# Query/key stacking moved from a DRAM round trip to direct SBUF-to-SBUF DMAs, and the two input buffers merged into one three-slot ring

A Trainium2 kernel in raw Bass, reviewed for correctness before it was run.

## The reference

~~~python
import numpy as np
import jax
import jax.numpy as jnp
def _softmax(x, axis=-1):
    return jax.nn.softmax(x, axis=axis)
def _gelu(x):
    return jax.nn.gelu(x, approximate=True)
def _silu(x):
    return jax.nn.silu(x)
def _sigmoid(x):
    return jax.nn.sigmoid(x)
def _layernorm(x, axis=-1, eps=1e-05):
    m = jnp.mean(x, axis=axis, keepdims=True)
    v = jnp.var(x, axis=axis, keepdims=True)
    return (x - m) / jnp.sqrt(v + eps)
def _scatter_add(tgt, idx, src, axis=0):
    return tgt.at[idx].add(src)
def _segment_sum(src, seg, n):
    return jax.ops.segment_sum(src, seg, n)
kernel_name = 'mk_seq_preln_d1_jaxref_r4_e22d92'
def setup_inputs(seed: int=0):
    np.random.seed(seed)
    _w = jnp.asarray
    def _L0_attn_setup():
        import jax, jax.numpy as jnp
        import numpy as np
        NUM_HEADS = 16
        EMBED_DIM = 256
        def _linear_attention(x, Wq, bq, Wk, bk, Wv, bv, Wo, bo):
            B, S, D = x.shape
            H = NUM_HEADS
            hd = D // H
            v = (x @ Wv + bv).reshape(B, S, H, hd)
            q = (x @ Wq + bq).reshape(B, S, H, hd)
            k = (x @ Wk + bk).reshape(B, S, H, hd)
            q = jax.nn.elu(q) + 1.0
            k = jax.nn.elu(k) + 1.0
            qT = q.transpose(1, 0, 2, 3)
            kT = k.transpose(1, 0, 2, 3)
            vT = v.transpose(1, 0, 2, 3)
            s0 = jnp.zeros((B, H, hd, hd), dtype=x.dtype)
            z0 = jnp.zeros((B, H, hd), dtype=x.dtype)
            def step(carry, qkv):
                s, z = carry
                q_i, k_i, v_i = qkv
                s = s + jnp.einsum('bhd,bhm->bhdm', k_i, v_i)
                z = z + k_i
                qs = jnp.einsum('bhd,bhdm->bhm', q_i, s)
                qz = jnp.einsum('bhd,bhd->bh', q_i, z)[..., None]
                return ((s, z), qs / (qz + 1e-06))
            (_, _), values = jax.lax.scan(step, (s0, z0), (qT, kT, vT))
            values = values.transpose(1, 0, 2, 3).reshape(B, S, D)
            return values @ Wo + bo
        key = jax.random.key(seed)
        ks = jax.random.split(key, 6)
        B, S, D = (4, 512, EMBED_DIM)
        sc = 1.0 / np.sqrt(D)
        return {'x': jax.random.normal(ks[0], (B, S, D), dtype=jnp.float32), 'mask': jnp.ones((B, S), dtype=jnp.int32), 'Wq': jax.random.normal(ks[1], (D, D), dtype=jnp.float32) * sc, 'bq': jnp.zeros((D,), dtype=jnp.float32), 'Wk': jax.random.normal(ks[2], (D, D), dtype=jnp.float32) * sc, 'bk': jnp.zeros((D,), dtype=jnp.float32), 'Wv': jax.random.normal(ks[3], (D, D), dtype=jnp.float32) * sc, 'bv': jnp.zeros((D,), dtype=jnp.float32), 'Wo': jax.random.normal(ks[4], (D, D), dtype=jnp.float32) * sc, 'bo': jnp.zeros((D,), dtype=jnp.float32)}
    _L0_attn_in = _L0_attn_setup()
    def _L0_ffn_setup():
        import jax, jax.numpy as jnp
        import numpy as np
        S, B, H, F, E, K = (512, 2, 256, 512, 8, 2)
        def _moe_forward(hidden_states, router_w, w1, b1, w2, b2):
            s, b, h = hidden_states.shape
            T = s * b
            x = hidden_states.reshape(T, h)
            logits = jnp.einsum('th,eh->te', x, router_w)
            topk_logits, topk_idx = jax.lax.top_k(logits, K)
            probs = jax.nn.softmax(topk_logits, axis=-1)
            combine = jnp.zeros((T, E), dtype=x.dtype)
            combine = combine.at[jnp.arange(T)[:, None], topk_idx].add(probs.astype(x.dtype))
            hmid = jnp.einsum('th,efh->etf', x, w1) + b1[:, None, :]
            hmid = jax.nn.gelu(hmid, approximate=False)
            y = jnp.einsum('etf,ehf->eth', hmid, w2) + b2[:, None, :]
            out = jnp.einsum('eth,te->th', y, combine)
            return out.reshape(s, b, h)
        key = jax.random.key(seed)
        ks = jax.random.split(key, 6)
        std = 0.02
        return {'hidden_states': jax.random.normal(ks[0], (S, B, H), dtype=jnp.float32), 'router_w': jax.random.normal(ks[1], (E, H), dtype=jnp.float32) * std, 'w1': jax.random.normal(ks[2], (E, F, H), dtype=jnp.float32) * (1.0 / np.sqrt(H)), 'b1': jnp.zeros((E, F), dtype=jnp.float32), 'w2': jax.random.normal(ks[3], (E, H, F), dtype=jnp.float32) * (1.0 / np.sqrt(F)), 'b2': jnp.zeros((E, H), dtype=jnp.float32)}
    _L0_ffn_in = _L0_ffn_setup()
    _d = {'L0_attn_x': _L0_attn_in['x'], 'L0_attn_mask': _L0_attn_in['mask'], 'L0_attn_Wq': _L0_attn_in['Wq'], 'L0_attn_bq': _L0_attn_in['bq'], 'L0_attn_Wk': _L0_attn_in['Wk'], 'L0_attn_bk': _L0_attn_in['bk'], 'L0_attn_Wv': _L0_attn_in['Wv'], 'L0_attn_bv': _L0_attn_in['bv'], 'L0_attn_Wo': _L0_attn_in['Wo'], 'L0_attn_bo': _L0_attn_in['bo'], 'L0_ffn_router_w': _L0_ffn_in['router_w'], 'L0_ffn_w1': _L0_ffn_in['w1'], 'L0_ffn_b1': _L0_ffn_in['b1'], 'L0_ffn_w2': _L0_ffn_in['w2'], 'L0_ffn_b2': _L0_ffn_in['b2']}
    _x0 = _d['L0_attn_x']
    _d['L0_attn_x'] = jax.random.normal(jax.random.fold_in(jax.random.key(seed), 1), (4, 2048, 256), dtype=_x0.dtype)
    del _x0
    return _d
def reference(L0_attn_x, L0_attn_mask, L0_attn_Wq, L0_attn_bq, L0_attn_Wk, L0_attn_bk, L0_attn_Wv, L0_attn_bv, L0_attn_Wo, L0_attn_bo, L0_ffn_router_w, L0_ffn_w1, L0_ffn_b1, L0_ffn_w2, L0_ffn_b2):
    def _L0_attn_ref(x, mask, Wq, bq, Wk, bk, Wv, bv, Wo, bo):
        import jax, jax.numpy as jnp
        import numpy as np
        NUM_HEADS = 16
        EMBED_DIM = 256
        def _linear_attention(x, Wq, bq, Wk, bk, Wv, bv, Wo, bo):
            B, S, D = x.shape
            H = NUM_HEADS
            hd = D // H
            v = (x @ Wv + bv).reshape(B, S, H, hd)
            q = (x @ Wq + bq).reshape(B, S, H, hd)
            k = (x @ Wk + bk).reshape(B, S, H, hd)
            q = jax.nn.elu(q) + 1.0
            k = jax.nn.elu(k) + 1.0
            qT = q.transpose(1, 0, 2, 3)
            kT = k.transpose(1, 0, 2, 3)
            vT = v.transpose(1, 0, 2, 3)
            s0 = jnp.zeros((B, H, hd, hd), dtype=x.dtype)
            z0 = jnp.zeros((B, H, hd), dtype=x.dtype)
            def step(carry, qkv):
                s, z = carry
                q_i, k_i, v_i = qkv
                s = s + jnp.einsum('bhd,bhm->bhdm', k_i, v_i)
                z = z + k_i
                qs = jnp.einsum('bhd,bhdm->bhm', q_i, s)
                qz = jnp.einsum('bhd,bhd->bh', q_i, z)[..., None]
                return ((s, z), qs / (qz + 1e-06))
            (_, _), values = jax.lax.scan(step, (s0, z0), (qT, kT, vT))
            values = values.transpose(1, 0, 2, 3).reshape(B, S, D)
            return values @ Wo + bo
        return _linear_attention(x, Wq, bq, Wk, bk, Wv, bv, Wo, bo)
    def _L0_ffn_ref(hidden_states, router_w, w1, b1, w2, b2):
        import jax, jax.numpy as jnp
        import numpy as np
        S, B, H, F, E, K = (512, 2, 256, 512, 8, 2)
        def _moe_forward(hidden_states, router_w, w1, b1, w2, b2):
            s, b, h = hidden_states.shape
            T = s * b
            x = hidden_states.reshape(T, h)
            logits = jnp.einsum('th,eh->te', x, router_w)
            topk_logits, topk_idx = jax.lax.top_k(logits, K)
            probs = jax.nn.softmax(topk_logits, axis=-1)
            combine = jnp.zeros((T, E), dtype=x.dtype)
            combine = combine.at[jnp.arange(T)[:, None], topk_idx].add(probs.astype(x.dtype))
            hmid = jnp.einsum('th,efh->etf', x, w1) + b1[:, None, :]
            hmid = jax.nn.gelu(hmid, approximate=False)
            y = jnp.einsum('etf,ehf->eth', hmid, w2) + b2[:, None, :]
            out = jnp.einsum('eth,te->th', y, combine)
            return out.reshape(s, b, h)
        return _moe_forward(hidden_states, router_w, w1, b1, w2, b2)
    x = L0_attn_x
    x = x + _L0_attn_ref(_layernorm(x, axis=-1), L0_attn_mask, L0_attn_Wq, L0_attn_bq, L0_attn_Wk, L0_attn_bk, L0_attn_Wv, L0_attn_bv, L0_attn_Wo, L0_attn_bo)
    x = x + _L0_ffn_ref(_layernorm(x, axis=-1), L0_ffn_router_w, L0_ffn_w1, L0_ffn_b1, L0_ffn_w2, L0_ffn_b2)
    return x
_drawn_inputs = setup_inputs
def setup_inputs(seed=0):
    import zlib
    import numpy as np
    out = dict(_drawn_inputs(seed))
    spreads = {'L0_attn_bq': (0.0, 1.462),
     'L0_attn_bk': (0.0, 2.0),
     'L0_attn_bv': (0.0, 0.1),
     'L0_attn_bo': (0.0, 0.1),
     'L0_ffn_b1': (0.0, 0.1),
     'L0_ffn_b2': (0.0, 0.1)}
    factors = {}
    for name, (base, spread) in spreads.items():
        noise = np.random.default_rng([zlib.crc32(name.encode()), seed]).standard_normal(out[name].shape)
        drawn = base * np.exp(spread * noise) if base else spread * noise
        out[name] = jnp.asarray(drawn.astype(out[name].dtype))
    for name, factor in factors.items():
        out[name] = (out[name] * factor).astype(out[name].dtype)
    return out
~~~

## The kernel before

This version passed the check below.

Parts that the change does not touch are left out, as marked.

~~~python
import math
from contextlib import ExitStack
import concourse.bass as bass
from concourse import mybir
F32, F16, BF16 = mybir.dt.float32, mybir.dt.float16, mybir.dt.bfloat16
I32, U32 = mybir.dt.int32, mybir.dt.uint32
ACT = mybir.ActivationFunctionType
ALU = mybir.AluOpType
AX = mybir.AxisListType
P = 128
B, S, D = 4, 2048, 256
H, HD = 16, 16
E, F = 8, 512
T = B * S
C = 128
STEPS = S // C
KC = D // P
VC = HD + 1
HC = H // KC
PAIRS = H // 2
STACK = 3 * 2 * HD
FC = F // P
MT = 256
CAP = T + MT
UNITS = (2 * T + E * (P - 1)) // P
FULL = 2 * T // MT
SINGLES = UNITS - 2 * FULL
SPLIT = (SINGLES + 1) // 2
NT = SPLIT + FULL
NS = SINGLES + FULL
DUMMY_UNITS = 4 * MT
DUMMY = E * CAP
ROWS = DUMMY + E * MT
ROW = D + 4
TOKEN, PROB1, PROB2, FIRST = range(D, ROW)
WS = 16.0
QS = 0.5
EPS = 1e-5
DEN_EPS = 1e-6 * QS * QS
C_IDENT, C_IOTA8, C_CAPS, C_TRI8, C_TILES = 0, 128, 136, 144, 208
C_POW, C_LN, C_PAD = 280, 284, 285
PADS = 2 * (E + 1)
C_TOKEN, C_END = C_PAD + PADS, C_PAD + PADS + STEPS * B
BR = 32
H_TRI, H_ONES, H_END = 0, 128, 256
B_IDENT, B_MASK, B_BLOCK, B_END = 0, P, P + C, P + C + KC * HC * VC
def constants():
    import numpy as np
    p = np.arange(P)
    f = np.zeros((P, C_END), np.float32)
    f[:, C_IDENT:C_IDENT + P] = np.eye(P)
    f[:, C_IOTA8:C_IOTA8 + E] = np.arange(E)
    f[:, C_CAPS:C_CAPS + E] = np.arange(E) * CAP
    f[:, C_TRI8:C_TRI8 + E * E] = (np.arange(E)[:, None] >= np.arange(E)).reshape(-1)
# ... lines 55 to 59 left out
    h = np.zeros((P, H_END), np.float16)
    h[:, H_TRI:H_TRI + P] = p[:, None] < p
    h[:, H_ONES:] = 1
    b = np.zeros((P, B_END), np.float32)
    b[:, B_IDENT:B_IDENT + P] = np.eye(P)
    b[:, B_MASK:B_MASK + C] = np.where(p[:, None] <= p, 0.0, -1e30)
    b[:, B_BLOCK:] = np.tile(np.repeat(p[:, None] // HD == np.arange(HC), VC, axis=1), (1, KC))
    return f, h, b
def build(nc, x, wqkvo, bqk, bv, bo, rw, w1, b1, w2, b2, cf, ch, cb, out):
    qk_dram = nc.dram_tensor("qk_parts", (2, 2, 4, P, B * C), F16, kind="Internal").ap()
    xg_dram = nc.dram_tensor("expert_in", (ROWS, ROW), F32, kind="Internal").ap()
    x_steps = x.rearrange("(b i p) d -> i p b d", b=B, p=C)
    out_steps = out[0:T].rearrange("(b i p) d -> i p b d", b=B, p=C)
    with ExitStack() as ctx:
        def sem(name):
            return ctx.enter_context(nc.semaphore(name))
        def sb(name, shape, dt, where=ctx):
            return where.enter_context(nc.sbuf_tensor(name, shape, dt))
        def ps(name):
            return ctx.enter_context(nc.psum_tensor(name, [P, 512], F32))
        w1s = sb("w1s", [P, 2, E * KC, F], F16)
        was = sb("was", [P, 2, 4, KC, D], F16)
        cfs = sb("cfs", [P, C_END], F32)
# ... lines 83 to 96 left out
        kf = sb("kf", [P, 2, B * C], F32, att)
        qkhl = sb("qkhl", [P, 2, 2 * KC, B * C], F16, att)
        bqks = sb("bqks", [P, 4], F32, att)
        negb = sb("negb", [P, 4], F32, att)
        linb = sb("linb", [P, 4], F32, att)
        bvs = sb("bvs", [P, D], F32, att)
        boh = sb("boh", [2 * BR, D], F16, att)
        rws = sb("rws", [P, KC, E], F32, att)
        w1raw = sb("w1raw", [P, F], F32, att)
        xs = sb("xs", [P, B, D], F32, att)
        xr = sb("xr", [P, 2, B, D], F32, att)
        st1 = sb("st1", [P, B, 6], F32, att)
        mv1 = sb("mv1", [P, B, 3], F32, att)
        ve1 = sb("ve1", [P, B], F32, att)
        rs1 = sb("rs1", [P, B], F32, att)
        sh1 = sb("sh1", [P, B], F32, att)
        st2 = sb("st2", [P, B, 6], F32, att)
        mv2 = sb("mv2", [P, B, 3], F32, att)
        ve2 = sb("ve2", [P, B], F32, att)
        rs2 = sb("rs2", [P, B], F32, att)
        xn = sb("xn", [P, B, D], F32, att)
        xT = sb("xT", [P, 2, KC, B * C], F16, att)
        et = sb("et", [P, 2, B * C], F32, att)
# ... lines 120 to 184 left out
        LOGITS, POS, COUNT = KC * C, KC * C + B * E, KC * C + 2 * B * E
# ... lines 186 to 188 left out
        CONSTS = 16 * 6
# ... lines 190 to 192 left out
        wsplit_hi = sem("wsplit_hi")
        wsplit_lo = sem("wsplit_lo")
        bias_prep = sem("bias_prep")
        ones_set = sem("ones_set")
        zero_set = sem("zero_set")
        qst_zero, zero_col, pow_set = sem("qst_zero"), sem("zero_col"), sem("pow_set")
        pads_set, pads_out, spare_out = sem("pads_set"), sem("pads_out"), sem("spare_out")
        x_in = sem("x_in")
        ln1_st, ln1_mv, ln1_ve, ln1_rs = sem("ln1_st"), sem("ln1_mv"), sem("ln1_ve"), sem("ln1_rs")
        ln1_sh = sem("ln1_sh")
        ln2_st, ln2_mv, ln2_ve, ln2_rs = sem("ln2_st"), sem("ln2_mv"), sem("ln2_ve"), sem("ln2_rs")
        xn_done, xr_in, bo_hi, bo_lo = sem("xn_done"), [sem("xr_in0"), sem("xr_in1")], sem("bo_hi"), sem("bo_lo")
        xT_ps, xT_hi, xT_lo = sem("xT_ps"), sem("xT_hi"), sem("xT_lo")
        qk_ps, qk_neg, qk_lin, qk_f = sem("qk_ps"), sem("qk_neg"), sem("qk_lin"), sem("qk_f")
        qk_hi, qk_lo, q_out, k_out = sem("qk_hi"), sem("qk_lo"), sem("q_out"), sem("k_out")
        stack_in = [sem("stack_in0"), sem("stack_in1")]
        v_ps, v_done, v_hi, v_lo = sem("v_ps"), sem("v_done"), sem("v_hi"), sem("v_lo")
        kn_ps, kn_done = sem("kn_ps"), sem("kn_done")
        sc_ps, sc_hi, sc_lo = sem("sc_ps"), sem("sc_hi"), sem("sc_lo")
        o_ps, den_add, den_rec, at_done = sem("o_ps"), sem("den_add"), sem("den_rec"), sem("at_done")
        u_ps, ut_done, state_new = sem("u_ps"), sem("ut_done"), sem("state_new")
        aT_ps, aT_hi, aT_lo, wo_ps = sem("aT_ps"), sem("aT_hi"), sem("aT_lo"), sem("wo_ps")
        x1_done, x1_out = sem("x1_done"), sem("x1_out")
        xn2_done, xn2T_ps, xn2T_done, lg_ps = sem("xn2_done"), sem("xn2T_ps"), sem("xn2T_done"), sem("lg_ps")
        rt = sem("rt")
# ... lines 218 to 222 left out
        TAB = 30
        RT = 11
        def front_of(j, c):
            return 2 * j + c, j + c // 2
        END = STEPS + 3
# ... lines 228 to 279 left out
        def added_of(j, c):
            return ADDED0 + 32 * (j + c // 2 + 1) - 16 * (c % 2 == 0)
        def feature_rows(m, par):
            return qf[:, par, m] if m < 2 else kf[:, m - 2]
        def carry_wait(engine):
            engine.sem_inc(passed[engine.engine], 1)
        block = ctx.enter_context(nc.Block())
        @block.sync
        def _(sp):
            sp.dma_start(xs[:], x_steps[0]).then_inc(x_in, 16)
            sp.dma_start(cfs[:], cf).then_inc(cf_in, 16)
            sp.dma_start(bqks[:], bqk).then_inc(consts_in, 16)
            sp.dma_start(chs[:], ch).then_inc(consts_in, 16)
            sp.dma_start(bvs[:], bv.partition_broadcast(P)).then_inc(consts_in, 16)
            sp.dma_start(bos[:], bo.partition_broadcast(P)).then_inc(consts_in, 16)
            sp.dma_start(rws[:], rw.rearrange("(k p) e -> p k e", p=P)).then_inc(consts_in, 16)
            sp.dma_start(b1s[:], b1).then_inc(consts_in, 16)
            sp.dma_start(w1raw[:], w1[:, 0:F]).then_inc(w1_in, 16)
            def body(j, c, front=True, back=True):
                i, _ = front_of(j, c)
                r, _ = front_of(j, c - 2)
                fr, ro, nx = front and real(j, c), real(j, c - 2), front and real(j, c + 1)
                lead = fr and c < 2
                if nx:
                    sp.wait_ge(xn_done, 4 * i + 4)
                    sp.dma_start(xs[:], x_steps[bass.ds(i + 1, 1)].rearrange("i p b d -> p (i b) d")).then_inc(x_in, 16)
                if ro:
                    sp.wait_ge(x1_done, 4 * r + 4)
                    sp.dma_start(out_steps[bass.ds(r, 1)].rearrange("i p b d -> p (i b) d"), x1[:]).then_inc(x1_out, 16)
                if fr:
                    par = c % 2
                    sp.dma_start(xr[:, par], x_steps[bass.ds(i, 1)].rearrange("i p b d -> p (i b) d")).then_inc(xr_in[par], 16)
                    rows = qk_dram[par].rearrange("t (h k) p n -> t h (k p) n", h=2)
                    def send(t, sent):
                        sp.wait_ge(qk_hi, 4 * i + 2 * t + 2)
                        sp.wait_ge(qk_lo, 4 * i + 2 * t + 2)
                        if c >= 2 and t == 0:
                            sp.wait_ge(stack_in[par], 144 * (j + c // 2))
                        sp.dma_start(qk_dram[par, t].rearrange("m p n -> p m n"), qkhl[:, t]).then_inc(sent, 16)
                    if lead:
                        send(0, q_out)
                        send(1, k_out)
                    for t, sent in enumerate((q_out, k_out)):
                        if not lead:
                            send(t, sent)
                        sp.wait_ge(sent, 16 * i + 16)
                        if t == 0 and c >= 2:
                            sp.wait_ge(sc_ps, 16 * (i - 1))
                        elif t == 0:
                            sp.wait_ge(wsplit_lo, 4)
                            sp.wait_ge(qst_zero, 2)
                        for part in range(3):
                            if t == 1:
                                src = rows[1, part // 2].rearrange("(a r) n -> r a n", r=2 * HD)
                                sp.dma_start(kst[2 * HD * part:2 * HD * (part + 1), par], src).then_inc(stack_in[par], 16)
                                continue
                            src = rows[0, part % 2].rearrange("(a e d) n -> e d a n", e=2, d=HD)
                            for e in range(2):
                                r0 = 2 * HD * part + HD * e
                                sp.dma_start(qst[r0:r0 + HD, par, :, e], src[e]).then_inc(stack_in[par], 16)
                if c == 1 and front:
                    sp.wait_ge(w1_lo, 1)
                    sp.dma_start(w1raw[:], w1[:, F:2 * F]).then_inc(w1_in, 16)
                if fr and nx and c > 0:
                    sp.wait_ge(w1_lo, i + 1)
                    sp.dma_start(w1raw[:], w1[:, bass.ds(i * F + F, F)]).then_inc(w1_in, 16)
                if c == 2:
                    sp.wait_ge(pads_set, 3)
                    for n in range(E):
# ... lines 349 to 357 left out
                if c == STEPS:
                    for n in range(W2Q):
                        sp.wait_ge(*((sc_ps, 16 * STEPS) if n < W2Q // 2 else (o_ps, 4 * STEPS)))
                        sp.dma_start(w2raw[:, n * W2E:(n + 1) * W2E].rearrange("p e f d -> p (e f d)"),
                                     w2[:, n * W2E * FC * D:(n + 1) * W2E * FC * D]).then_inc(w2_in[n], 16)
# ... lines 363 to 366 left out
            for e in range(E):
                row = sp.value_load(tails_i[0:1, e:e + 1], min_val=0, max_val=ROWS - MT)
                sp.dma_start(xg_dram[bass.ds(row, MT)].rearrange("(s p) d -> p s d", p=P), pads[:]).then_inc(tail_out, 16)
            sp.wait_ge(tab, TAB)
            def load(j, c):
# ... lines 372 to 384 left out
                for h, row in enumerate(rows):
                    part = xg[:, c % 2, h:h + 1] if is_split(j, c) else xg[:, c % 2]
                    sp.dma_start(part, xg_dram[bass.ds(row, size), :].rearrange("(s p) d -> p s d", p=P)).then_inc(xg_in[c % 2], 16)
            tiles(sp, load, 0)
        @block.tensor
        def _(pe):
# ... lines 391 to 397 left out
            def body(j, c, front=True, back=True):
# ... lines 399 to 406 left out
                def first_transposes():
                    if c >= 1:
                        pe.wait_ge(v_done, 2 * i)
                    for b in range(B):
                        pe.wait_ge(xn_done, 4 * i + b + 1)
                        for k in range(KC):
                            mm = nc.tensor.transpose(pF[k][:, b * C:(b + 1) * C], xn[:, b, k * P:(k + 1) * P], ident)
                            if b == B - 1:
                                mm.then_inc(xT_ps, 1)
                def x_transposes(k):
                    if k == 0:
                        pe.wait_ge(xn_done, 4 * i + 4)
                    if c >= 1:
                        pe.wait_ge(v_done, 2 * i - 1 + k)
# ... lines 421 to 423 left out
                def project(m):
# ... lines 425 to 430 left out
                    if c == 0 and m % 2 == 0:
                        pe.wait_ge(wsplit_lo, w + 1)
                    split3(pF[m % 2][:], lambda a, k: was[:, a, w, k, k0:k0 + P], lambda a, k: xT[:, a, k], KC,
                           ((0, 0), (1, 0), (0, 1)), (xT_lo, 2 * i + 2) if m == 0 else None).then_inc(qk_ps, 1)
                def values(n):
                    pe.wait_ge(qk_lin, 4 * i + 3 + n)
                    if c == 0 and n == 0:
                        pe.wait_ge(wsplit_lo, 3)
                    for b in (2 * n, 2 * n + 1):
                        mm = split3(pF[n][:, (b % 2) * D:(b % 2 + 1) * D], lambda a, k: xT[:, a, k, b * C:(b + 1) * C],
                                    lambda a, k: was[:, a, 2, k], KC)
                    mm.then_inc(v_ps, 1)
                def k_rows(n):
                    if n == 0:
                        pe.wait_ge(qk_f, 4 * s + 4)
                        if not first_s:
                            pe.wait_ge(ut_done, 4 * s)
                    else:
                        pe.wait_ge(kn_done, 2 * s + 1)
                    for b in (2 * n, 2 * n + 1):
                        for k in range(KC):
                            c0 = (b % 2) * D + k * P
                            mm = nc.tensor.transpose(pU[:, c0:c0 + P], kf[:, k, b * C:(b + 1) * C], ident)
                    mm.then_inc(kn_ps, 1)
                def scores(b, n):
                    g = 16 * s + 4 * b + n
                    if b == n == 0:
                        pe.wait_ge(stack_in[sp_], 144 * (j + (c - 1) // 2 + 1))
                    if not fr and b == 0 and n >= 2:
                        pe.wait_ge(v_done, min(2 * (c + 1), 2 * STEPS))
                    elif not (first_s and 4 * b + n < 2):
                        pe.wait_ge(sc_lo, g - 1 if fr or b == 0 else g - 3)
                    o = score_bank(fr, n)
                    nc.tensor.matmul(o[:], ident16, mask16, start=True, stop=False, skip_group_check=True)
                    for e in range(2):
                        pr = 2 * n + e
                        mm = nc.tensor.matmul(o[:, e * 2 * C:(e + 1) * 2 * C], kst[0:STACK, sp_, pr, b * C:(b + 1) * C],
                                              qst[0:STACK, sp_, pr, :, b * C:(b + 1) * C], start=False, stop=(e == 1),
                                              skip_group_check=True)
                    mm.then_inc(sc_ps, 1)
                def attend(b):
                    g = 4 * s + b
# ... lines 473 to 502 left out
                def out_project(s, b):
                    g = 4 * s + b
                    pe.wait_ge(aT_lo, g + 1)
                    if not (first_s and b == 0):
                        pe.wait_ge(x1_done, g)
                    if first_s and b == 0:
                        pe.wait_ge(bo_lo, 1)
                    nc.tensor.matmul(pA[:, D:2 * D], chs[0:2 * BR, H_ONES:H_ONES + P], boh[:], start=True, stop=False)
                    split3(pA[:, D:2 * D], lambda a, k: aT[:, a, k], lambda a, k: was[:, a, 3, k], KC, go_on=True).then_inc(wo_ps, 1)
                def route_transpose(b):
                    g = 4 * r + b
# ... lines 514 to 545 left out
                if c == 1 and not front:
                    pe.wait_ge(consts_in, CONSTS)
                    pe.wait_ge(wsplit_lo, 4)
                if bk:
                    scores(0, 0)
# ... lines 551 to 693 left out
        def _(act):
            raw = kst[:].bitcast(F32).rearrange("p a b c -> p (a b c)")[:, 0:4 * KC * D]
            act.dma_start(cbs[:], cb).then_inc(cb_in, 16)
            act.dma_start(raw.rearrange("p (w n) -> p w n", w=4 * KC),
                          wqkvo.rearrange("w (k p) n -> p (w k) n", p=P)).then_inc(raw_in, 16)
            def normalise(i, half, first=False):
                if half == 0:
                    act.wait_ge(x_in, 16 * i + 16)
                    act.wait_ge(ln1_sh, i + 1)
                    if not first:
                        act.wait_ge(xT_ps, 2 * i)
                for b in (2 * half, 2 * half + 1):
                    nc.scalar.activation(xn[:, b], xs[:, b], ACT.Identity, bias=sh1[:, b:b + 1], scale=rs1[:, b:b + 1]).then_inc(xn_done, 1)
            def weight_high(w):
                nc.scalar.activation(was[:, 0, w], raw.rearrange("p (w k n) -> p w k n", w=4, k=KC)[:, w], ACT.Copy,
                                     scale=WS).then_inc(wsplit_hi, 1)
            act.wait_ge(zero_col, 1)
            nc.scalar.activation(qst[:, 1].bitcast(F32).rearrange("p a b c -> p (a b c)"),
                                 st2[:, 0, 0:1].to_broadcast([P, PAIRS * B * C]), ACT.Identity).then_inc(qst_zero, 1)
            for half in range(2):
                normalise(0, half, first=True)
            act.wait_ge(raw_in, 16)
            weight_high(0)
            def body(j, c, front=True, back=True):
# ... lines 718 to 729 left out
                def score_hi(b, n):
                    g = 16 * s + 4 * b + n
                    act.wait_ge(sc_ps, g + 1)
                    if n == 0 and not (c == 1 and b < 2):
                        act.wait_ge(o_ps, 4 * s + b - 1)
# ... lines 735 to 740 left out
                def feature_in(m):
# ... lines 742 to 744 left out
                    e_, l_ = et[:, m % 2], lt[:, m % 2]
                    nc.scalar.activation(e_, pF[m % 2][:], ACT.Relu, bias=negb[:, m:m + 1], scale=-1.0 / WS).then_inc(qk_neg, 1)
                    nc.scalar.activation(l_, pF[m % 2][:], ACT.Relu, bias=linb[:, m:m + 1], scale=QS / WS).then_inc(qk_lin, 1)
                def feature_exp(m):
                    e_ = et[:, m % 2]
                    act.wait_ge(qk_neg, 8 * i + 2 * m + 1)
                    nc.scalar.activation(e_, e_, ACT.Exp, bias=cfs[:, C_LN:C_LN + 1], scale=-1.0).then_inc(qk_neg, 1)
                def feature(m):
                    feature_in(m)
                    feature_exp(m)
                def qk_high(m):
                    act.wait_ge(qk_f, 4 * i + m + 1)
                    if c >= 1:
                        act.wait_ge(q_out if m < 2 else k_out, 16 * i)
                    nc.scalar.activation(qkhl[:, m // 2, m % KC], feature_rows(m, par), ACT.Copy).then_inc(qk_hi, 1)
                def v_high(i=i):
                    par = 0 if c == 1 and front else c % 2
                    act.wait_ge(v_done, 2 * i + 2)
                    if c >= 2:
                        act.wait_ge(o_ps, 4 * (i - 1))
                    nc.scalar.activation(vhl[:, par, 0].rearrange("p b n -> p (b n)"),
                                         v[:, par].rearrange("p b h c -> p (b h c)"), ACT.Copy).then_inc(v_hi, 1)
                def row_copy(b):
                    g = 4 * r + b
# ... lines 769 to 773 left out
                def out_hi(s, b):
                    g = 4 * s + b
                    act.wait_ge(aT_ps, g + 1)
                    nc.scalar.activation(aT[:, 0].rearrange("p k n -> p (k n)"), pA[:, 0:KC * C], ACT.Copy).then_inc(aT_hi, 1)
                def w1_high(i=i):
                    act.wait_ge(w1_in, 16 * i + 16)
                    nc.scalar.activation(w1s[:, 0, bass.ds(i, 1)].rearrange("p i f -> p (i f)"), w1raw[:], ACT.Copy,
                                         scale=WS).then_inc(w1_hi, 1)
                if fr:
                    x_hi(0)
                    x_hi(1)
                if c == 0:
# ... lines 786 to 788 left out
                    act.wait_ge(consts_in, CONSTS)
                    nc.scalar.activation(boh[:], bos[0:2 * BR], ACT.Copy, scale=WS / BR).then_inc(bo_hi, 1)
                if bk:
                    score_hi(0, 0)
# ... lines 793 to 798 left out
                if sc:
                    act.wait_ge(rt, RT * q + 2)
                    for b in range(B):
                        nc.scalar.activation(one_exp[:, b, 1:2], mx[:, b, 0:1], ACT.Exp, bias=mx[:, b, 1:2], scale=-1.0).then_inc(top_exp, 1)
                if c == STEPS + 1:
                    w2_high(0)
# ... lines 805 to 877 left out
            def w2_high(n):
                act.wait_ge(w2_in[n], 16)
                nc.scalar.activation(w2s[:, 0, n * W2E:(n + 1) * W2E].rearrange("p e f d -> p (e f d)"),
                                     w2raw[:, n * W2E:(n + 1) * W2E].rearrange("p e f d -> p (e f d)"), ACT.Copy,
                                     scale=WS).then_inc(w2_hi, 1)
            iterations(act, body)
            for n in range(2, W2Q):
                w2_high(n)
            def tile(j, c):
                t, _ = front_of(j, c)
                p1 = (c + 1) % 2
                def gelus():
# ... lines 890 to 893 left out
                    for f in range(FC):
                        act.wait_ge(h_ps, 2 * t + 3 + f // 2)
                        for h, e in enumerate(experts):
                            c0 = (f % 2) * MT + h * P
                            nc.scalar.activation(g[:, p1, f, h * P:h * P + width], hidden[p1][f // 2][:, c0:c0 + width], ACT.Gelu,
                                                 bias=b1s[:, bass.ds(e * FC + f, 1)], scale=1.0 / WS).then_inc(gelu, 1)
                def rows_high():
                    act.wait_ge(gt_ps, t + 3)
# ... lines 902 to 921 left out
        def _(dve):
            V = nc.vector
# ... lines 924 to 927 left out
            for par in range(2):
                V.memset(v[:, par].rearrange("p b h c -> p (b h) c")[:, :, HD:VC], 1.0).then_inc(ones_set, 1)
            def norm_moments(i, st, mv, ve, sems):
                dve.wait_ge(sems[0], 4 * i + 4)
                carry_wait(dve)
                for b in range(B):
                    V.bn_aggr(mv[:, b, 0:2], st[:, b]).then_inc(sems[1], 1)
                dve.wait_ge(sems[1], 4 * i + 4)
                V.tensor_reduce(ve[:], mv[:, :, 1:3], AX.X, ALU.add).then_inc(sems[2], 1)
            def stats2(s, b):
                dve.wait_ge(x1_done, 4 * s + b + 1)
                V.bn_stats(st2[:, b], x1[:, b]).then_inc(ln2_st, 1)
            def norm1_stats(i):
                dve.wait_ge(x_in, 16 * i + 16)
                for b in range(B):
                    V.bn_stats(st1[:, b], xs[:, b]).then_inc(ln1_st, 1)
            def norm1_shift(i, first=False):
                dve.wait_ge(ln1_rs, i + 1)
                if not first:
                    dve.wait_ge(xn_done, 4 * i)
                V.scalar_tensor_tensor(sh1[:], mv1[:, :, 0], -1.0, rs1[:], ALU.mult, ALU.mult).then_inc(ln1_sh, 1)
            def body(j, c, front=True, back=True):
                i, _ = front_of(j, c)
                s, _ = front_of(j, c - 1)
                r, rh = front_of(j, c - 2)
# ... lines 953 to 971 left out
                def attention(b):
                    g = 4 * s + b
                    dve.wait_ge(o_ps, g + 1)
                    o = pO[:, 0:H * VC].rearrange("p (h c) -> p h c", c=VC)
                    V.tensor_scalar(rden[:, 0], o[:, :, HD], DEN_EPS, None, ALU.add).then_inc(den_add, 1)
                    dve.wait_ge(den_add, g + 1)
                    V.reciprocal(rden[:, 1], rden[:, 0]).then_inc(den_rec, 1)
# ... lines 979 to 981 left out
                    V.tensor_tensor(at[:].rearrange("p (h c) -> p h c", c=HD), o[:, :, 0:HD],
                                    rden[:, 1].unsqueeze(2).to_broadcast([P, H, HD]), ALU.mult).then_inc(at_done, 1)
                def state_part(b):
                    g = 4 * s + b
                    dve.wait_ge(u_ps, g + 1)
                    if not (c == 1 and b < 2):
                        dve.wait_ge(state_new, g - 1)
                    V.tensor_tensor(ut[:, b % 2], pU[:, 0:KC * HC * VC], block_mask, ALU.mult).then_inc(ut_done, 1)
                def out_lo(s, b):
                    g = 4 * s + b
                    dve.wait_ge(aT_hi, g + 1)
                    V.tensor_tensor(aT[:, 1].rearrange("p k n -> p (k n)"), pA[:, 0:KC * C], aT[:, 0].rearrange("p k n -> p (k n)"),
                                    ALU.subtract).then_inc(aT_lo, 1)
                def residual(s, b, buffer):
                    g = 4 * s + b
                    s_par, s_half = (c - 1) % 2, j + (c - 1) // 2
                    dve.wait_ge(wo_ps, g + 1)
                    if b == 0:
                        dve.wait_ge(xr_in[s_par], 16 * (s_half + 1))
                        if c >= 2:
                            dve.wait_ge(x1_out, 16 * s)
                            dve.wait_ge(xn2_done, 4 * s)
                    V.scalar_tensor_tensor(x1[:, b], pA[:, D:2 * D], 1.0 / WS, xr[:, buffer, b], ALU.mult, ALU.add).then_inc(x1_done, 1)
                    stats2(s, b)
                def values(n):
                    dve.wait_ge(v_ps, 2 * i + 1 + n)
                    if c >= 2 and n == 0:
                        dve.wait_ge(u_ps, 4 * (i - 1))
                    V.scalar_tensor_tensor(v[:, par, 2 * n:2 * n + 2, :, 0:HD],
                                           pF[n][:].rearrange("p (b h c) -> p b h c", b=2, h=H), 1.0 / WS,
                                           bvs[:].rearrange("p (h c) -> p h c", h=H).unsqueeze(1).to_broadcast([P, 2, H, HD]),
                                           ALU.mult, ALU.add).then_inc(v_done, 1)
                links = [0]
# ... lines 1015 to 1059 left out
                def w1_low(i=i):
                    dve.wait_ge(w1_hi, i + 1)
                    V.scalar_tensor_tensor(w1s[:, 1, bass.ds(i, 1)].rearrange("p i f -> p (i f)"), w1raw[:], WS,
                                           w1s[:, 0, bass.ds(i, 1)].rearrange("p i f -> p (i f)"), ALU.mult, ALU.subtract).then_inc(w1_lo, 1)
                def feature(m):
                    dve.wait_ge(qk_neg, 8 * i + 2 * m + 2)
                    dve.wait_ge(qk_lin, 4 * i + m + 1)
                    if c == 1 and m == 2:
                        dve.wait_ge(kn_ps, 2)
                    V.tensor_tensor(feature_rows(m, par), et[:, m % 2], lt[:, m % 2], ALU.add).then_inc(qk_f, 1)
                def low(m):
                    dve.wait_ge(qk_hi, 4 * i + m + 1)
                    V.tensor_tensor(qkhl[:, m // 2, KC + m % KC], feature_rows(m, par), qkhl[:, m // 2, m % KC], ALU.subtract).then_inc(qk_lo, 1)
                if fr:
                    x_lo(0)
                    x_lo(1)
                if fr and c < 2:
                    if c == 0:
                        attention_weight(1)
                        dve.wait_ge(bo_hi, 1)
                        V.scalar_tensor_tensor(boh[BR:2 * BR], bos[BR:2 * BR], WS / BR, boh[BR:2 * BR], ALU.mult, ALU.subtract).then_inc(bo_lo, 1)
                        norm1_stats(1)
                        norm_moments(1, st1, mv1, ve1, (ln1_st, ln1_mv, ln1_ve))
# ... lines 1083 to 1101 left out
                        w1_low(0)
                        V.tensor_copy(dummy_token[:], cfs[:, C_PAD + 2:C_PAD + PADS]).then_inc(pads_set, 1)
                        for n in range(2):
                            V.tensor_copy(pads[:, n, TOKEN:TOKEN + 1], cfs[:, C_PAD + n:C_PAD + n + 1]).then_inc(pads_set, 1)
                    return
                if bk:
                    score_lo(0, 0)
                if ro:
                    out_lo(r, 3)
                    residual(r, 2, c % 2)
                if bk:
                    score_lo(0, 1)
                if sc and c != STEPS:
                    row_data()
                if bk:
                    score_lo(0, 2)
                if ro:
                    residual(r, 3, c % 2)
                if ro and c != STEPS:
                    norm_moments(r, st2, mv2, ve2, (ln2_st, ln2_mv, ln2_ve))
                if bk:
                    score_lo(0, 3)
                if sc and c != STEPS:
                    router_slots()
                if bk:
                    score_lo(1, 0)
                if c == STEPS:
# ... lines 1129 to 1147 left out
                    if bk:
                        out_lo(s, 0)
                        score_lo(1, 2)
                    if ro:
                        norm2_apply(2)
                        norm2_apply(3)
                    if bk:
                        score_lo(1, 3)
                if bk:
                    residual(s, 0, sp_)
                if bk:
                    score_lo(2, 0)
                    attention(1)
                    state_part(1)
                left = c == 1 and not front
                if nx or left:
                    norm1_stats(i + 1)
                if fr and c >= 2:
                    w1_low()
                if bk:
                    score_lo(2, 1)
                if bk:
                    out_lo(s, 1)
                    score_lo(2, 2)
                    score_lo(2, 3)
                if nx or left:
                    norm_moments(i + 1, st1, mv1, ve1, (ln1_st, ln1_mv, ln1_ve))
                if fr:
                    values(0)
                if bk:
                    residual(s, 1, sp_)
                if nx or left:
                    norm1_shift(i + 1)
                if bk:
                    score_lo(3, 0)
                    score_lo(3, 1)
                    attention(2)
                    state_part(2)
                    score_lo(3, 2)
                    score_lo(3, 3)
# ... lines 1188 to 1207 left out
            def attention_weight(w):
                dve.wait_ge(wsplit_hi, w + 1)
                V.scalar_tensor_tensor(was[:, 1, w], raw[:, w], WS, was[:, 0, w], ALU.mult, ALU.subtract).then_inc(wsplit_lo, 1)
            attention_weight(0)
            def w2_low(n):
# ... lines 1213 to 1272 left out
            def tile(j, c):
# ... lines 1274 to 1301 left out
                if is_tile(j, c):
# ... lines 1303 to 1308 left out
                    for h, e in enumerate(experts):
                        rows, n = (slice(h, h + 1), 1) if is_split(j, c) else (slice(0, 2), 2)
                        V.scalar_tensor_tensor(yt[:, c % 2, rows], y_bank[c % 2][:].rearrange("p (s d) -> p s d", s=2)[:, rows], 1.0 / WS,
                                               b2s[:, bass.ds(e, 1)].to_broadcast([P, n, D]), ALU.mult, ALU.add).then_inc(y_biased, 1)
                    dve.wait_ge(y_biased, biased_of(j, c))
                    for s in range(halves(j, c)):
# ... lines 1315 to 1318 left out
        def _(pool):
            G = nc.gpsimd
# ... lines 1321 to 1323 left out
            def body(j, c, front=True, back=True):
# ... lines 1325 to 1331 left out
                def feature(m):
# ... lines 1333 to 1336 left out
                    if c >= 1 and m == 2:
                        pool.wait_ge(kn_ps, 2 * i)
                    G.tensor_tensor(feature_rows(m, par), et[:, m % 2], lt[:, m % 2], ALU.add).then_inc(qk_f, 1)
                def low(m):
                    pool.wait_ge(qk_hi, 4 * i + m + 1)
                    G.tensor_tensor(qkhl[:, m // 2, KC + m % KC], feature_rows(m, par), qkhl[:, m // 2, m % KC], ALU.subtract).then_inc(qk_lo, 1)
                def state_add(b):
                    g = 4 * s + b
# ... lines 1345 to 1355 left out
                def v_low(i=i):
                    par = 0 if c == 1 and front else c % 2
                    pool.wait_ge(v_hi, i + 1)
                    G.tensor_tensor(vhl[:, par, 1].rearrange("p b n -> p (b n)"), v[:, par].rearrange("p b h c -> p (b h c)"),
                                    vhl[:, par, 0].rearrange("p b n -> p (b n)"), ALU.subtract).then_inc(v_lo, 1)
                if fr and c < 2:
                    if c == 0:
# ... lines 1363 to 1404 left out
            pool.wait_ge(ones_set, 5)
            G.memset(qst[:, 0].bitcast(F32).rearrange("p a b c -> p (a b c)"), 0.0).then_inc(qst_zero, 1)
            pool.wait_ge(pow_set, 1)
            rstd(0, ve1, rs1, ln1_ve, ln1_rs, lg[:, 0, 0:B])
# ... lines 1409 to 1411 left out
            def tile(j, c):
# ... lines 1413 to 1425 left out
                n = halves(j, c)
                G.tensor_copy(to_token[:, c % 2, 0:n], row_token[:, bass.ds(t, 1), 0:n].rearrange("p t s -> p (t s)")).then_inc(token_copy, 1)
                if not is_split(j, c):
                    pool.wait_ge(added[0], even)
# ... lines 1430 to 1444 left out
def kernel(**inputs):
# ... lines 1446 to 1467 left out
    for name, val in data.items():
        arrays[name] = np.ascontiguousarray(val)
        args.append(nc.dram_tensor(name, arrays[name].shape, mybir.dt.from_np(arrays[name].dtype), kind="ExternalInput").ap())
    args.append(nc.dram_tensor("out", (T + (E + 1) * MT, D), F32, kind="ExternalOutput").ap())
# ... lines 1472 to 1475 left out
~~~

## The change

The change removes the DRAM scratch tensor for the high and low halves of q and k, and builds the stacked score operands `qst` and `kst` with DMAs straight from `qkhl`. Each group of loads starts as soon as the half it needs is ready, and separate q and k semaphores per parity release `qkhl` for the next step. The layernorm input `xs` and the residual copy `xr` become one ring of `XB = 3` slots, so every x step is loaded once, ahead of its use, and stays resident until its residual has been added.

~~~diff
--- before.py
+++ after.py
@@ -41,8 +41,10 @@
 C_POW, C_LN, C_PAD = 280, 284, 285
 PADS = 2 * (E + 1)
 C_TOKEN, C_END = C_PAD + PADS, C_PAD + PADS + STEPS * B
 BR = 32
+XB = 3
+Q_LOADS, K_LOADS = 24, 12
 H_TRI, H_ONES, H_END = 0, 128, 256
 B_IDENT, B_MASK, B_BLOCK, B_END = 0, P, P + C, P + C + KC * HC * VC
 def constants():
     import numpy as np
@@ -65,9 +67,8 @@
     b[:, B_MASK:B_MASK + C] = np.where(p[:, None] <= p, 0.0, -1e30)
     b[:, B_BLOCK:] = np.tile(np.repeat(p[:, None] // HD == np.arange(HC), VC, axis=1), (1, KC))
     return f, h, b
 def build(nc, x, wqkvo, bqk, bv, bo, rw, w1, b1, w2, b2, cf, ch, cb, out):
-    qk_dram = nc.dram_tensor("qk_parts", (2, 2, 4, P, B * C), F16, kind="Internal").ap()
     xg_dram = nc.dram_tensor("expert_in", (ROWS, ROW), F32, kind="Internal").ap()
     x_steps = x.rearrange("(b i p) d -> i p b d", b=B, p=C)
     out_steps = out[0:T].rearrange("(b i p) d -> i p b d", b=B, p=C)
     with ExitStack() as ctx:
@@ -102,10 +103,9 @@
         bvs = sb("bvs", [P, D], F32, att)
         boh = sb("boh", [2 * BR, D], F16, att)
         rws = sb("rws", [P, KC, E], F32, att)
         w1raw = sb("w1raw", [P, F], F32, att)
-        xs = sb("xs", [P, B, D], F32, att)
-        xr = sb("xr", [P, 2, B, D], F32, att)
+        xs = sb("xs", [P, XB, B, D], F32, att)
         st1 = sb("st1", [P, B, 6], F32, att)
         mv1 = sb("mv1", [P, B, 3], F32, att)
         ve1 = sb("ve1", [P, B], F32, att)
         rs1 = sb("rs1", [P, B], F32, att)
@@ -200,13 +200,14 @@
         x_in = sem("x_in")
         ln1_st, ln1_mv, ln1_ve, ln1_rs = sem("ln1_st"), sem("ln1_mv"), sem("ln1_ve"), sem("ln1_rs")
         ln1_sh = sem("ln1_sh")
         ln2_st, ln2_mv, ln2_ve, ln2_rs = sem("ln2_st"), sem("ln2_mv"), sem("ln2_ve"), sem("ln2_rs")
-        xn_done, xr_in, bo_hi, bo_lo = sem("xn_done"), [sem("xr_in0"), sem("xr_in1")], sem("bo_hi"), sem("bo_lo")
+        xn_done, bo_hi, bo_lo = sem("xn_done"), sem("bo_hi"), sem("bo_lo")
         xT_ps, xT_hi, xT_lo = sem("xT_ps"), sem("xT_hi"), sem("xT_lo")
         qk_ps, qk_neg, qk_lin, qk_f = sem("qk_ps"), sem("qk_neg"), sem("qk_lin"), sem("qk_f")
-        qk_hi, qk_lo, q_out, k_out = sem("qk_hi"), sem("qk_lo"), sem("q_out"), sem("k_out")
-        stack_in = [sem("stack_in0"), sem("stack_in1")]
+        qk_hi, qk_lo = sem("qk_hi"), sem("qk_lo")
+        q_in = [sem("q_in0"), sem("q_in1")]
+        k_in = [sem("k_in0"), sem("k_in1")]
         v_ps, v_done, v_hi, v_lo = sem("v_ps"), sem("v_done"), sem("v_hi"), sem("v_lo")
         kn_ps, kn_done = sem("kn_ps"), sem("kn_done")
         sc_ps, sc_hi, sc_lo = sem("sc_ps"), sem("sc_hi"), sem("sc_lo")
         o_ps, den_add, den_rec, at_done = sem("o_ps"), sem("den_add"), sem("den_rec"), sem("at_done")
@@ -285,9 +286,9 @@
             engine.sem_inc(passed[engine.engine], 1)
         block = ctx.enter_context(nc.Block())
         @block.sync
         def _(sp):
-            sp.dma_start(xs[:], x_steps[0]).then_inc(x_in, 16)
+            sp.dma_start(xs[:, 0], x_steps[0]).then_inc(x_in, 16)
             sp.dma_start(cfs[:], cf).then_inc(cf_in, 16)
             sp.dma_start(bqks[:], bqk).then_inc(consts_in, 16)
             sp.dma_start(chs[:], ch).then_inc(consts_in, 16)
             sp.dma_start(bvs[:], bv.partition_broadcast(P)).then_inc(consts_in, 16)
@@ -298,46 +299,45 @@
             def body(j, c, front=True, back=True):
                 i, _ = front_of(j, c)
                 r, _ = front_of(j, c - 2)
                 fr, ro, nx = front and real(j, c), real(j, c - 2), front and real(j, c + 1)
-                lead = fr and c < 2
-                if nx:
-                    sp.wait_ge(xn_done, 4 * i + 4)
-                    sp.dma_start(xs[:], x_steps[bass.ds(i + 1, 1)].rearrange("i p b d -> p (i b) d")).then_inc(x_in, 16)
                 if ro:
                     sp.wait_ge(x1_done, 4 * r + 4)
                     sp.dma_start(out_steps[bass.ds(r, 1)].rearrange("i p b d -> p (i b) d"), x1[:]).then_inc(x1_out, 16)
+                if nx:
+                    if c >= 2:
+                        sp.wait_ge(xn_done, 4 * (i - 2) + 4)
+                    sp.dma_start(xs[:, (c + 1) % XB], x_steps[bass.ds(i + 1, 1)].rearrange("i p b d -> p (i b) d")).then_inc(x_in, 16)
                 if fr:
                     par = c % 2
-                    sp.dma_start(xr[:, par], x_steps[bass.ds(i, 1)].rearrange("i p b d -> p (i b) d")).then_inc(xr_in[par], 16)
-                    rows = qk_dram[par].rearrange("t (h k) p n -> t h (k p) n", h=2)
-                    def send(t, sent):
-                        sp.wait_ge(qk_hi, 4 * i + 2 * t + 2)
-                        sp.wait_ge(qk_lo, 4 * i + 2 * t + 2)
-                        if c >= 2 and t == 0:
-                            sp.wait_ge(stack_in[par], 144 * (j + c // 2))
-                        sp.dma_start(qk_dram[par, t].rearrange("m p n -> p m n"), qkhl[:, t]).then_inc(sent, 16)
-                    if lead:
-                        send(0, q_out)
-                        send(1, k_out)
-                    for t, sent in enumerate((q_out, k_out)):
-                        if not lead:
-                            send(t, sent)
-                        sp.wait_ge(sent, 16 * i + 16)
-                        if t == 0 and c >= 2:
-                            sp.wait_ge(sc_ps, 16 * (i - 1))
-                        elif t == 0:
-                            sp.wait_ge(wsplit_lo, 4)
-                            sp.wait_ge(qst_zero, 2)
-                        for part in range(3):
-                            if t == 1:
-                                src = rows[1, part // 2].rearrange("(a r) n -> r a n", r=2 * HD)
-                                sp.dma_start(kst[2 * HD * part:2 * HD * (part + 1), par], src).then_inc(stack_in[par], 16)
-                                continue
-                            src = rows[0, part % 2].rearrange("(a e d) n -> e d a n", e=2, d=HD)
-                            for e in range(2):
+                    def q_rows(part):
+                        for e in range(2):
+                            for a in range(PAIRS // KC):
                                 r0 = 2 * HD * part + HD * e
-                                sp.dma_start(qst[r0:r0 + HD, par, :, e], src[e]).then_inc(stack_in[par], 16)
+                                p0 = 2 * HD * a + HD * e
+                                lo = KC * (part % 2)
+                                sp.dma_start(qst[r0:r0 + HD, par, a::PAIRS // KC, e],
+                                             qkhl[p0:p0 + HD, 0, lo:lo + KC]).then_inc(q_in[par], 16)
+                    def k_rows(part):
+                        for a in range(PAIRS // KC):
+                            lo = KC * (part // 2)
+                            sp.dma_start(kst[2 * HD * part:2 * HD * (part + 1), par, a::PAIRS // KC],
+                                         qkhl[2 * HD * a:2 * HD * (a + 1), 1, lo:lo + KC]).then_inc(k_in[par], 16)
+                    if c >= 2:
+                        sp.wait_ge(sc_ps, 16 * (i - 1))
+                    else:
+                        sp.wait_ge(wsplit_lo, 4)
+                        sp.wait_ge(qst_zero, 2)
+                    sp.wait_ge(qk_hi, 4 * i + 2)
+                    q_rows(0)
+                    q_rows(2)
+                    sp.wait_ge(qk_lo, 4 * i + 2)
+                    q_rows(1)
+                    sp.wait_ge(qk_hi, 4 * i + 4)
+                    k_rows(0)
+                    k_rows(1)
+                    sp.wait_ge(qk_lo, 4 * i + 4)
+                    k_rows(2)
                 if c == 1 and front:
                     sp.wait_ge(w1_lo, 1)
                     sp.dma_start(w1raw[:], w1[:, F:2 * F]).then_inc(w1_in, 16)
                 if fr and nx and c > 0:
@@ -454,9 +454,10 @@
                     mm.then_inc(kn_ps, 1)
                 def scores(b, n):
                     g = 16 * s + 4 * b + n
                     if b == n == 0:
-                        pe.wait_ge(stack_in[sp_], 144 * (j + (c - 1) // 2 + 1))
+                        pe.wait_ge(q_in[sp_], 16 * Q_LOADS * (j + (c - 1) // 2 + 1))
+                        pe.wait_ge(k_in[sp_], 16 * K_LOADS * (j + (c - 1) // 2 + 1))
                     if not fr and b == 0 and n >= 2:
                         pe.wait_ge(v_done, min(2 * (c + 1), 2 * STEPS))
                     elif not (first_s and 4 * b + n < 2):
                         pe.wait_ge(sc_lo, g - 1 if fr or b == 0 else g - 3)
@@ -702,9 +703,9 @@
                     act.wait_ge(ln1_sh, i + 1)
                     if not first:
                         act.wait_ge(xT_ps, 2 * i)
                 for b in (2 * half, 2 * half + 1):
-                    nc.scalar.activation(xn[:, b], xs[:, b], ACT.Identity, bias=sh1[:, b:b + 1], scale=rs1[:, b:b + 1]).then_inc(xn_done, 1)
+                    nc.scalar.activation(xn[:, b], xs[:, i % XB, b], ACT.Identity, bias=sh1[:, b:b + 1], scale=rs1[:, b:b + 1]).then_inc(xn_done, 1)
             def weight_high(w):
                 nc.scalar.activation(was[:, 0, w], raw.rearrange("p (w k n) -> p w k n", w=4, k=KC)[:, w], ACT.Copy,
                                      scale=WS).then_inc(wsplit_hi, 1)
             act.wait_ge(zero_col, 1)
@@ -754,9 +755,12 @@
                     feature_exp(m)
                 def qk_high(m):
                     act.wait_ge(qk_f, 4 * i + m + 1)
                     if c >= 1:
-                        act.wait_ge(q_out if m < 2 else k_out, 16 * i)
+                        if m < 2:
+                            act.wait_ge(q_in[1 - par], 16 * Q_LOADS * (j + (c - 1) // 2 + 1))
+                        else:
+                            act.wait_ge(k_in[1 - par], 16 * K_LOADS * (j + (c - 1) // 2 + 1))
                     nc.scalar.activation(qkhl[:, m // 2, m % KC], feature_rows(m, par), ACT.Copy).then_inc(qk_hi, 1)
                 def v_high(i=i):
                     par = 0 if c == 1 and front else c % 2
                     act.wait_ge(v_done, 2 * i + 2)
@@ -939,9 +943,9 @@
                 V.bn_stats(st2[:, b], x1[:, b]).then_inc(ln2_st, 1)
             def norm1_stats(i):
                 dve.wait_ge(x_in, 16 * i + 16)
                 for b in range(B):
-                    V.bn_stats(st1[:, b], xs[:, b]).then_inc(ln1_st, 1)
+                    V.bn_stats(st1[:, b], xs[:, i % XB, b]).then_inc(ln1_st, 1)
             def norm1_shift(i, first=False):
                 dve.wait_ge(ln1_rs, i + 1)
                 if not first:
                     dve.wait_ge(xn_done, 4 * i)
@@ -991,18 +995,16 @@
                     g = 4 * s + b
                     dve.wait_ge(aT_hi, g + 1)
                     V.tensor_tensor(aT[:, 1].rearrange("p k n -> p (k n)"), pA[:, 0:KC * C], aT[:, 0].rearrange("p k n -> p (k n)"),
                                     ALU.subtract).then_inc(aT_lo, 1)
-                def residual(s, b, buffer):
+                def residual(s, b):
                     g = 4 * s + b
-                    s_par, s_half = (c - 1) % 2, j + (c - 1) // 2
                     dve.wait_ge(wo_ps, g + 1)
                     if b == 0:
-                        dve.wait_ge(xr_in[s_par], 16 * (s_half + 1))
                         if c >= 2:
                             dve.wait_ge(x1_out, 16 * s)
                             dve.wait_ge(xn2_done, 4 * s)
-                    V.scalar_tensor_tensor(x1[:, b], pA[:, D:2 * D], 1.0 / WS, xr[:, buffer, b], ALU.mult, ALU.add).then_inc(x1_done, 1)
+                    V.scalar_tensor_tensor(x1[:, b], pA[:, D:2 * D], 1.0 / WS, xs[:, s % XB, b], ALU.mult, ALU.add).then_inc(x1_done, 1)
                     stats2(s, b)
                 def values(n):
                     dve.wait_ge(v_ps, 2 * i + 1 + n)
                     if c >= 2 and n == 0:
@@ -1107,17 +1109,17 @@
                 if bk:
                     score_lo(0, 0)
                 if ro:
                     out_lo(r, 3)
-                    residual(r, 2, c % 2)
+                    residual(r, 2)
                 if bk:
                     score_lo(0, 1)
                 if sc and c != STEPS:
                     row_data()
                 if bk:
                     score_lo(0, 2)
                 if ro:
-                    residual(r, 3, c % 2)
+                    residual(r, 3)
                 if ro and c != STEPS:
                     norm_moments(r, st2, mv2, ve2, (ln2_st, ln2_mv, ln2_ve))
                 if bk:
                     score_lo(0, 3)
@@ -1153,9 +1155,9 @@
                         norm2_apply(3)
                     if bk:
                         score_lo(1, 3)
                 if bk:
-                    residual(s, 0, sp_)
+                    residual(s, 0)
                 if bk:
                     score_lo(2, 0)
                     attention(1)
                     state_part(1)
@@ -1174,9 +1176,9 @@
                     norm_moments(i + 1, st1, mv1, ve1, (ln1_st, ln1_mv, ln1_ve))
                 if fr:
                     values(0)
                 if bk:
-                    residual(s, 1, sp_)
+                    residual(s, 1)
                 if nx or left:
                     norm1_shift(i + 1)
                 if bk:
                     score_lo(3, 0)
~~~

## The check

The check is the build for the chip, then a run in the instruction-level simulator with its race detector on. The run must end, and the outputs must be finite and agree with the reference within bounds. The ways it can end:

A. it passes
B. a data race: two accesses to the same memory (SBUF, PSUM or DRAM) that nothing orders, a PSUM bank conflict among them
C. a semaphore race: a wait that different increments can meet, or an increment or clear that is not ordered with a wait and can change what the wait sees
D. deadlock or hang: instructions wait on each other for ever, whether the build finds the cycle, the simulator stops, or the run times out
E. NaN or inf turns up in an output or on the way
F. wrong values: finite, but they differ from the reference by more than the check allows
G. a read of memory that was never written or still holds another tile's data, or an access out of bounds
H. the build refuses the kernel: no space, an operand or instruction that the hardware rules do not allow, or a check of the builder such as low-precision accumulation
I. the chip stops the program with an error

## The review, before the run

**x loads on `x_in` (least trust).** The old SP body waited `xn_done >= 4*i + 4` before loading step i+1, so only one x load was ever in flight and one semaphore was enough. Now `xs[:, 0]` is loaded, the constants follow, and `body(0, 0)` reaches `if nx:` with `c = 0`. The wait there is guarded by `if c >= 2:`, so SP issues the load into `xs[:, 1]` with no wait after the first load.

Both loads increment `x_in` by 16. `norm1_stats(0)` and `normalise(0, ...)` wait for `x_in >= 16`, with up to 32 increments outstanding. Eight from load 0 and eight from load 1 meet that wait while part of slot 0 is unwritten. The Trainium skill's "DMA: Bandwidth & Descriptors" describes this hazard: completion is not FIFO per issuing engine, and two in-flight DMAs sharing a semaphore can fill each other's count. No instruction orders load 1's increment after the step-0 wait.

Load 2, at `c = 1`, also has no wait of its own. The step-0 `wsplit_lo`, `qk_hi` and `qk_lo` waits probably put it behind DVE's wait for load 1. ACT's `x_in >= 32` wait may still be open.

From `c = 2`, `x1_done >= 4*r + 4` stands first. DVE passes `norm1_stats(c)` in trip c-1, before `residual(c-2, 3)` in trip c, so DVE's waits are ordered. ACT's probably are too, through `aT_hi`.

**xs slot reuse.** Load i+1 overwrites the slot of step i-2. Its readers are bn_stats and normalise, covered by `xn_done >= 4*(i-2)+4`, and the residual, covered by `x1_done >= 4*r+4` with r = i-2. Safe. Space is unchanged: 4 + 8 KiB before, 12 KiB now.

**Ring index.** The load uses `(c + 1) % XB`; readers use `i % XB` and `s % XB`. These agree when j is 0, or when the loop unrolls by a multiple of six with a static i. `iterations` is not shown. The one-time `c == 2` block and the plain integer indices suggest full unrolling. A two-step runtime loop would break this.

**Layout.** The old global row is `a*32 + e*16 + d` with eight pairs, and k = pair // 4. The new `a::4` picks pairs a and a+4, matching `lo:lo+KC`, from partitions `32a + 16e`. The q parts stay hi, lo, hi (`part % 2`) and the k parts hi, hi, lo (`part // 2`). Shapes are [16,2,512] and [32,2,512] on both sides. Safe.

**Counts.** q has 3·2·4 = 24 loads and k has 3·4 = 12, equal to `Q_LOADS` and `K_LOADS`. At s = c-1 the PE expects 384 and 192 times `(c-1)//2 + 1`, which matches. Every wait asks for a complete group. Step i+2's increments follow both PE's wait (through `sc_ps`) and ACT's wait (through `qk_hi`). Safe.

**qkhl reuse.** `qk_high` waits for all of step i-1's q or k loads. `low` waits on `qk_hi`, so it inherits that order. Early `q_rows(0)` and `q_rows(2)` read indices 0:2 while `low` writes 2:4. Safe.

**qst/kst reuse.** `sc_ps >= 16*(i-1)` covers the step two back. `wsplit_lo >= 4` protects `raw`, which aliases `kst`, and `qst_zero >= 2` protects the zero fill.

**Deadlock.** ACT's `qk_high` at c = 1 now depends on step-0 loads that wait for `wsplit_lo >= 4`; formerly it needed only the sends. This hangs if the fourth weight split comes after that point in hidden ACT or DVE code. It more likely sits in step 0. The steady state has no cycle: `residual(r, 3)` precedes `norm1_stats(i+1)` on DVE.

**Numerics.** The operands hold the same values as before, and the residual reads the same x.

Chances: A 15%, B 6%, C 60%, D 6%, E 1%, F 3%, G 1%, H 7%, I 1%.

Forecast: C

## The result

The version failed with a semaphore race.

~~~text
SemaphoreRace: SP (I-61) increments semaphore 120:x_in from 16 to 32 and is not ordered after Activation (I-10884)'s wait for it >= 16, which can be met by SP (I-52) (incremented it to 16) and also by this update: on hardware the wait may pass after either.
~~~

## The repair

A later version passed the same check. Against the failing version:

~~~diff
--- before.py
+++ after.py
@@ -300,18 +300,19 @@
                 i, _ = front_of(j, c)
                 r, _ = front_of(j, c - 2)
                 fr, ro, nx = front and real(j, c), real(j, c - 2), front and real(j, c + 1)
                 if ro:
                     sp.wait_ge(x1_done, 4 * r + 4)
                     sp.dma_start(out_steps[bass.ds(r, 1)].rearrange("i p b d -> p (i b) d"), x1[:]).then_inc(x1_out, 16)
                 if nx:
                     if c >= 2:
                         sp.wait_ge(xn_done, 4 * (i - 2) + 4)
+                    sp.wait_ge(ln1_st, 4 * i + 4)
                     sp.dma_start(xs[:, (c + 1) % XB], x_steps[bass.ds(i + 1, 1)].rearrange("i p b d -> p (i b) d")).then_inc(x_in, 16)
                 if fr:
                     par = c % 2
                     def q_rows(part):
                         for e in range(2):
                             for a in range(PAIRS // KC):
                                 r0 = 2 * HD * part + HD * e
                                 p0 = 2 * HD * a + HD * e
                                 lo = KC * (part % 2)
~~~

## Why

**The lines.** The new SP body loads the next step of x under `if nx:` with its only wait guarded:

`if c >= 2:`
`sp.wait_ge(xn_done, 4 * (i - 2) + 4)`

In the first trip, c = 0, no wait precedes that load. `if ro:` does not apply yet, and the wait is skipped. All loads of x increment the one semaphore `x_in` by 16.

**Matching the message.** SP starts with `sp.dma_start(xs[:, 0], x_steps[0]).then_inc(x_in, 16)`. Eight further loads follow: `cfs`, `bqks`, `chs`, `bvs`, `bos`, `rws`, `b1s` and `w1raw`. If the first is I-52, these are I-53 to I-60, and the next instruction is I-61: the load of step 1 into `xs[:, 1]`. That fits "from 16 to 32" and agrees with the code, in which no wait stands between the two x loads.

The wait for 16 on Activation is `act.wait_ge(x_in, 16 * i + 16)` with i = 0, in `normalise(0, 0, first=True)`. With both loads outstanding, 32 increments are on the way and the wait needs 16. A mixture from the two loads can satisfy it, so passing it does not prove that slot 0 has landed.

`norm1_stats` on DVE has the same wait. The printed message names only Activation's.

The earlier kernel put `sp.wait_ge(xn_done, 4 * i + 4)` before each such load. That wait protected the single `xs` buffer, and it also kept a second `x_in` load from being in flight. With three slots, loads 1 and 2 no longer need the first job. For c below 2 the change removed the wait and put nothing in its place for the second job.

**The repair.** It adds one line before the load: `sp.wait_ge(ln1_st, 4 * i + 4)`. Each `norm1_stats(i)` waits for `x_in >= 16*i + 16` and then makes four `ln1_st` increments. At i = 0, SP therefore issues load 1 only after DVE has seen `x_in` reach 16. Load 1 has not been issued at that time, so all 16 come from load 0. The same step repeats for each i, so load i+1 always starts after load i is complete.

This does not put load 1 after Activation's wait. Activation next waits for `ln1_sh`, and the `ln1_sh` increment for step 0 itself depends on the four `ln1_st` increments, through the moments and the reciprocal deviation. SP may pass `ln1_st >= 4` while Activation has not yet executed its `x_in` wait.

That is harmless. Whenever that wait passes, load 0 has landed. Slot 0 is next written by load 3, which at c = 2 waits for `xn_done >= 4`. The passing run shows that the checker accepts this order. The repair is a cure, not a silencing.

The retained `xn_done` wait concerns slot reuse and does not remove this race. For c >= 2 the new wait adds little. `x1_done >= 4 * r + 4` already follows `norm1_stats(i)` on DVE, which runs a trip before the last residuals of step i-2. The direct q/k loads and their semaphores are the same in the failing and the repaired version and have no part in the fault.

**Not settled.** The run stopped on load 1. Whether load 2 (c = 1) would also have been reported is not shown, since parts of the step-0 code on DVE are left out. The call `norm1_stats(0)` is also among the lines left out. A separate `x_in` semaphore per slot would be another repair (not run).

## On a chip

Yes, it could do harm: DVE could compute statistics of step 0, and ScalarE normalise it, while part of slot 0 is still stale, giving wrong values. This rests on the Trainium skill's "DMA: Bandwidth & Descriptors", which reports stale reads on trn2 when two DMAs in flight share one semaphore; this kernel was not run on a chip.

## The review in hindsight

The forecast was right, and for the right cause. The deciding step was to walk SP into the first trip: "SP issues the load into `xs[:, 1]` with no wait after the first load", followed by counting 32 outstanding increments against a wait for 16. It also named what the old `xn_done` wait had been doing for the semaphore.

One flaw concerns what must be ordered. For load 2 the review worried that "ACT's `x_in >= 32` wait may still be open", and it tried to cover Activation's waits for later steps "through `aT_hi`". That assumes every waiter must have passed before the next increment. The repair leaves Activation's step-0 wait unordered against load 1 and passes. What the shared count needs is that the previous load is known complete before the next is issued; here one engine's wait, with SP ordered after it, shows that. The chain from `ln1_st` to `ln1_sh`, as far as it is shown, makes it readable in the code that Activation's wait stays unordered.

## What to carry to other kernels

When a single buffer becomes a ring and a reuse wait is relaxed, check what else that wait ordered: it may have been the only thing keeping two DMAs on one semaphore from being in flight together. Walk the first trips separately, because a guard such as `if c >= 2:` can leave them with no wait at all. When successive loads share one semaphore and each is waited for by its own count, as with `x_in` here, check that the issuing engine is ordered after a wait that saw the previous load complete; with one semaphore per slot, check the same for the successive loads of each slot.
